# A change to a kernel

A Trainium2 kernel in Tile. Each change is traced through the code before it is run; then its result is given, and at the end why.

## The inputs

From the reference program:

~~~python
kernel_name = 'mk_pixart_seq_d1_seqx_r4_8f379d'
~~~

The reference program's inputs, by name, type and shape:

~~~text
x: float32 [8, 512, 256]
cond_1024: float32 [8, 256]
ctx_1024: float32 [8, 64, 256]
L0_xcond_ln_gamma: float32 [256]
L0_xcond_ln_beta: float32 [256]
L0_xcond_Wq: float32 [256, 256]
L0_xcond_Wk: float32 [256, 256]
L0_xcond_Wv: float32 [256, 256]
L0_xcond_router_W: float32 [768, 3]
L0_xcond_router_b: float32 [3]
L0_xcond_e_w1: float32 [3, 768, 512]
L0_xcond_e_b1: float32 [3, 512]
L0_xcond_e_w2: float32 [3, 512, 256]
L0_xcond_e_b2: float32 [3, 256]
L0_xcond_gate_w1: float32 [768, 256]
L0_xcond_gate_b1: float32 [256]
L0_xcond_gate_w2: float32 [256, 256]
L0_xcond_gate_b2: float32 [256]
L0_xcond_out_w: float32 [256, 256]
L0_xcond_out_b: float32 [256]
~~~

## The kernel

This version passes the check below. Parts that the changes do not touch are left out, as marked.

~~~python
from contextlib import ExitStack
import concourse.bass as bass
import concourse.tile as tile
from concourse import mybir
from concourse.masks import make_identity
from concourse._compat import with_exitstack
F32 = mybir.dt.float32
AF = mybir.ActivationFunctionType
ALU = mybir.AluOpType
AX = mybir.AxisListType
PSUM = bass.MemoryType.PSUM
@with_exitstack
# ... lines 13 to 36 left out
):
    nc = tc.nc
    P = 128
    B, T, H = x.shape
    CT = context.shape[1]
    E, C3, RH = e_w1.shape
    KH = H // P
    NT = T // P
    RC = RH // P
# ... lines 46 to 49 left out
    ED = E - 1
    NP = B // 2
    LN_EPS = 1e-5
    SCALE = float(H) ** -0.5
    const = ctx.enter_context(tc.tile_pool(name="const", bufs=1))
    dram = ctx.enter_context(tc.tile_pool(name="dram", bufs=2, space=bass.MemoryType.DRAM))
    setup = ctx.enter_context(tc.tile_pool(name="setup", bufs=2))
    xpool = ctx.enter_context(tc.tile_pool(name="xpool", bufs=2))
    npool = ctx.enter_context(tc.tile_pool(name="npool", bufs=2))
    work = ctx.enter_context(tc.tile_pool(name="work", bufs=2))
# ... lines 60 to 63 left out
    def bank(i, name):
        ps = psum.tile([P, 512], F32, tag=f"b{i}", name=name)
        bank_of[ps.name] = i
        return ps
# ... lines 68 to 79 left out
    def gpsimd_behind(column):
        nc.gpsimd.tensor_copy(behind_t, column)
# ... lines 82 to 84 left out
    TB = 32
    NH = T // 2
    NJ = NH // TB
    SIDES = [(i, h) for i in range(2) for h in range(2)]
# ... lines 89 to 94 left out
    def load_x(b):
# ... lines 96 to 141 left out
    for src, n in (
        (e_b1.rearrange("e (c p) -> (e c) p", p=P), NE),
        (gate_b1.rearrange("(c p) -> c p", p=P), KH),
        (ln_gamma.rearrange("(c p) -> c p", p=P), KH),
        (ln_beta.rearrange("(c p) -> c p", p=P), KH),
        (gate_b2.rearrange("(c p) -> c p", p=P), KH),
# ... lines 148 to 168 left out
    S1, S2, S4 = range(3)
    def load_first(g, part):
        src, n = (e_w1[g], RH) if g < E else (gate_w1, H)
# ... lines 172 to 177 left out
    def load_anchor(g):
        src = e_w1[g] if g < E else gate_w1
        nc.sync.dma_start(wa[g], rows_of(src[anchor, :]))
    def combine(a, sums, add):
        (a11, a12), (a21, a22) = a
        s1, s2, s4 = sums
        add(s1, a21, a22, ALU.add)
        add(s2, s1, a11, ALU.subtract)
        add(a21, a11, a21, ALU.subtract)
        add(s4, a12, s2, ALU.subtract)
# ... lines 188 to 209 left out
    QB = 32
# ... lines 211 to 229 left out
        for _ in range(n):
# ... lines 231 to 272 left out
        ps = bank(1, "ps_kq").rearrange("p (m n) -> p m n", n=H)
# ... lines 274 to 282 left out
        ps = bank(1 - m, f"ps_m_{m}")
# ... lines 284 to 289 left out
    def keep_keys(m):
        first = m0[:, m * B : (m + 1) * B]
# ... lines 292 to 298 left out
    def router_anchor():
        ps = bank(1, "ps_rb")
# ... lines 301 to 304 left out
        for k in range(KH):
            nc.tensor.matmul(
                ps[:ED, :B], rw2[:, k, :ED], beta_c[:, k : k + 1].to_broadcast([P, B]),
                start=False, stop=(k == KH - 1),
            )
        dst = rrow.rearrange("e (i j) -> e j i", i=2)
        src = ps[:ED, :B].rearrange("e (j i) -> e j i", i=2)
        nc.scalar.activation(dst, src, AF.Identity, bias=rb_c[:, 0:1])
    def store_router_anchor():
        nc.gpsimd.dma_start(rbd.rearrange("i j e -> e (i j)"), rrow)
    def load_router_column():
        nc.gpsimd.dma_start(
            rw_all.rearrange("p d e -> p (d e)"),
            router_W[:H, :].rearrange("d e -> (d e)").partition_broadcast(P),
        )
        nc.gpsimd.dma_start(gamma_all, ln_gamma.partition_broadcast(P))
    def router_column():
        nc.gpsimd.tensor_tensor(gg, rw_all[:, :, ED], rw_all[:, :, 0], ALU.subtract)
        nc.gpsimd.tensor_tensor(gg, gg, gamma_all, ALU.mult)
    def spread_router_bias():
        for i in range(2):
            nc.gpsimd.dma_start(
                rbias[row_half(i), :, :].rearrange("p j e -> p (j e)"),
                rbd[i].rearrange("j e -> (j e)").partition_broadcast(CT),
            )
    def store_router_rows(j):
        S["vrd", j] = dram.tile([2, ED, CT], F32, tag="vrd", name=f"vrd_{j}")
        for i in range(2):
            nc.gpsimd.dma_start(
                S["vrd", j][i].rearrange("e c -> c e"), S["vw", j][row_half(i), R0:]
            )
    def spread_router_rows(j):
        vrd = S.pop(("vrd", j))
        S["vr", j] = work.tile([P, ED, 2, TB], F32, tag="vr", name=f"vr_{j}", bufs=1)
        for i in range(2):
            nc.gpsimd.dma_start(
                S["vr", j][row_half(i), :, :, :].rearrange("p e g c -> p (e g c)"),
                vrd[i].rearrange("e c -> (e c)").partition_broadcast(CT),
            )
    abias = const.tile([P, NCH, B], F32, tag="abias", name="abias")
    ar = {}
    def turned(ps, rows_of_k, weights, first):
        for k in range(KH):
            w = weights[:, k, :].rearrange("p (c i f) -> p i c f", i=P // QB, f=QB)
            for i in range(P // QB):
                dst = ps[i * QB : (i + 1) * QB, first : first + weights.shape[2] // (P // QB)]
                nc.tensor.matmul(
                    dst.rearrange("p (c f) -> p c f", f=QB), rows_of_k[:, k, :], w[:, i, :, :],
                    start=(k == 0), stop=(k == KH - 1),
                )
    def anchor_rows(g):
        ps = bank(3, "ps_ar_e")[:, : KH * QB]
        turned(ps, condT, wa[g], 0)
        ar[g] = setup.tile([P, KH * QB], F32, tag="ar", name="ar_e", bufs=1)
        nc.vector.transpose(ar[g], ps)
    def late_anchors():
        ps = bank(7, "ps_ar")
# ... lines 362 to 364 left out
        blocks = work.tile([P, KH, T], F32, tag="xg", name="ar_blocks", bufs=1)[:, 0, :]
        n = E * P + KH * QB
        nc.vector.transpose(blocks[:, :n], ps[:, :n])
        for g in range(E):
            ar[g] = blocks[:, g * P : (g + 1) * P]
        ar["b2"] = blocks[:, E * P : n]
    def anchor_columns(g):
        n = RC if g < E else KH
        cs = slice(g * RC, g * RC + n)
        nc.vector.tensor_tensor(
            abias[:, cs, :],
            ar[g].rearrange("p (c b) -> p c b", b=QB)[:, :, :B],
            b1_c[:, cs].unsqueeze(2).to_broadcast([P, n, B]),
            ALU.add,
# ... lines 379 to 384 stand in the diff
    ow_sb = const.tile([P, KH, H], F32, tag="ow_sb", name="ow_sb")
    gw2_sb = const.tile([P, KH, H], F32, tag="gw2_sb", name="gw2_sb")
    gw2s = const.tile([P, 3, P], F32, tag="gw2s", name="gw2s")
    w2 = {}
    def load_blocks(dst, src, halved=0):
        for k, plane in enumerate(dst):
            for i in range(P // TB):
                lo = k * P + i * TB
                n = NH if k * (P // TB) + i < halved else T
                for t in range(0, T, n):
                    nc.sync.dma_start(
                        plane[i * TB : (i + 1) * TB, t : t + n].rearrange("r (j c) -> r j c", c=TB),
                        src[t : t + n, lo : lo + TB].rearrange("(j r) c -> r j c", r=TB),
                    )
    def late_scratch():
        scr = scratch(1, 1, "scr_wa")
        wa[1], wa[2] = by_k(scr[:, :HK], RH), by_k(scr[:, HK:], RH)
    def load_second(e):
        if e + 1 < E:
# ... lines 404 to 412 stand in the diff
        if u == 0:
            w2["T"] = [
                work.tile([P, T], F32, tag="r22", name="w2T_0", bufs=1),
                work.tile([P, 2, NJ, TB], F32, tag="w", name="w2T_1", bufs=1).rearrange(
                    "p g j c -> p (g j c)"
                ),
            ]
        for k in range(KH):
            nc.vector.transpose(
                w2["T"][u % 2][:, k * H : (k + 1) * H], w2[e][k][:, i * P : (i + 2) * P]
            )
    def second_layer(u):
        e, i = u // 2, 2 * (u % 2)
        ps = bank((4, 6, 7, 3)[u % 4], f"ps_w2o_{u}")
        for d in range(2):
            for k in range(KH):
                c = k * H + d * P
                nc.tensor.matmul(
                    ps[:, d * H : (d + 1) * H], w2["T"][u % 2][:, c : c + P], ow_sb[:, k, :],
                    start=(k == 0), stop=(k == KH - 1),
                )
        c = e * RC + i
# ... lines 435 to 440 stand in the diff
            [[a[:, :, k, i, :] for k in range(2)] for i in range(2)],
            [w2s[:, s, e * RC // 2 : (e + 1) * RC // 2, :] for s in (S1, S2, S4)],
            nc.gpsimd.tensor_tensor,
        )
    def second_bias():
        nc.vector.tensor_copy(b2o, ar["b2"].rearrange("p (i e) -> p i e", e=QB)[:, :, :E])
        for i in range(KH):
            nc.vector.tensor_scalar(
                b2o[:, i, 1:], b2o[:, i, 1:], b2o[:, i, 0:1], None, ALU.subtract
            )
        nc.vector.tensor_tensor(b2o[:, :, 0], b2o[:, :, 0], ob_c, ALU.add)
    S = {}
    def statistics(b, t0, t1):
        j, i = b // 2, b % 2
        if b % 2 == 0 and t0 == 0:
            S["mv", j] = work.tile([P, 2, NT, nc.vector.BN_AGGR_DIM], F32, tag="mv", name=f"mv_{j}")
            S["sd", j] = work.tile([P, 2, NT], F32, tag="sd", name=f"sd_{j}")
        for t in range(t0, t1):
            st = work.tile([P, nc.vector.BN_STATS_DIM], F32, tag="st", name=f"st_{b}_{t}")
            nc.vector.bn_stats(st, x_sb[b][:, t, :])
            nc.vector.bn_aggr(S["mv", j][:, i, t, :], st)
    def deviation(j, i):
        nc.scalar.activation(S["sd", j][:, i, :], S["mv", j][:, i, :, 1], AF.Sqrt, bias=eps_t)
    def normalize(b, t0=0, t1=NT):
        mv, sd = (S[n, b // 2][:, b % 2] for n in ("mv", "sd"))
        if t0 == 0:
            S["rstd", b] = work.tile([P, NT], F32, tag="rstd", name=f"rstd_{b}")
# ... lines 468 to 470 left out
        for t in range(t0, t1):
            nc.vector.tensor_scalar(
                xn[:, t, :], x_sb[b][:, t, :], mv[:, t, 0:1], rstd[:, t : t + 1], ALU.subtract, ALU.mult
            )
        S["xn", b] = xn
    def scale_x(dst, k, src, vector):
        if vector:
            nc.vector.tensor_scalar(
                dst, src, gamma_c[:, k : k + 1], beta_c[:, k : k + 1], ALU.mult, ALU.add
            )
        else:
            nc.scalar.activation(
                dst, src, AF.Identity, bias=beta_c[:, k : k + 1], scale=gamma_c[:, k : k + 1]
            )
    def transpose_x(b):
        S["nxT", b] = npool.tile([P, KH, T], F32, tag="nxT", name=f"nxT_{b}")
        for k in range(KH):
            pt = misc(f"pt_x_{b}_{k}")
            for t in range(NT):
# ... lines 490 to 493 left out
    def logits(j):
        if ("lg", j) not in S:
            S["lg", j] = work.tile([P, E, NJ], F32, tag="lg", name=f"lg_{j}")
            nc.gpsimd.memset(S["lg", j][:, 0, :], 0.0)
        return S["lg", j]
    def router_part(b, t0=0, t1=NT):
        j, a = b // 2, b % 2
        lg = logits(j)
        junk = work.tile([P, H], F32, tag="pv", name=f"junk_{b}", bufs=1)
        sums = lg[:, 2, a * NT : (a + 1) * NT]
        if j == 0:
            if t0 == 0:
                S["ls", b] = work.tile([P, NT], F32, tag="ls", name=f"ls_{b}")
            sums = S["ls", b]
        for t in range(t0, t1):
            nc.vector.scalar_tensor_tensor(
                junk, S["xn", b][:, t, :], 1.0, gg, ALU.mult, ALU.mult, accum_out=sums[:, t : t + 1]
            )
        if j == 0 and t1 == NT:
# ... lines 513 to 523 left out
    def regroup_x(b):
        xg = work.tile([P, KH, T], F32, tag="xg", name=f"xg_{b}", bufs=1)
        load_blocks([xg[:, k, :] for k in range(KH)], S["xd", b // 2][b % 2])
        S["xg", b] = xg
    def transpose_blocks(b):
        xg = S.pop(("xg", b))
# ... lines 530 to 534 left out
    def combine_x(j, engine, ts=range(4)):
        b11, b21, b12, b22 = (S["nxT", 2 * j + i][:, k, :] for i in range(2) for k in range(KH))
        if 0 in ts:
            S["T", j] = work.tile([P, 3, T], F32, tag="T", name=f"T_{j}", bufs=1)
        t1, t2, t4 = (S["T", j][:, i, :] for i in range(3))
        t3 = b12
        for i, (dst, p, q) in enumerate(((t1, b12, b11), (t2, b22, t1), (t3, b22, b12), (t4, b21, t2))):
# ... lines 542 to 544 left out
        ps = misc(f"ps_s_{j}")
# ... lines 546 to 556 left out
    def exponents(j):
        ps = S.pop(("ps_s", j))
# ... lines 559 to 568 left out
        if j == 0:
            nc.vector.tensor_tensor(w, w, by_token(mx), ALU.subtract)
            nc.scalar.activation(w, w, AF.Exp, scale=SCALE)
            return
        nmx = work.tile([P, NJ], F32, tag="nmx", name=f"nmx_{j}")
        nc.vector.tensor_scalar_mul(nmx, mx, -SCALE)
        for t in range(NJ):
            nc.scalar.activation(
                w[:, :, t, :], w[:, :, t, :], AF.Exp, bias=nmx[:, t : t + 1], scale=SCALE,
# ... lines 578 to 583 left out
    def by_token(a):
        return a.unsqueeze(1).unsqueeze(3).to_broadcast([P, 2, NJ, TB])
    def softmax(j):
        w, sm = S["w", j], S.pop(("sm", j))
        rs = work.tile([P, NJ], F32, tag="rs", name=f"rs_{j}")
        nc.vector.reciprocal(rs, sm)
        nc.vector.tensor_tensor(w, w, by_token(rs), ALU.mult)
    def turn_weights(j):
        wT, w = work.tile([P, T], F32, tag="wT", name=f"wT_{j}", bufs=1), S["w", j]
        S["wT", j] = wT
        nc.vector.transpose(wT, w.rearrange("p g j c -> p (g j c)"))
        for i, h in SIDES:
            nc.vector.transpose(
                wT[side(i, 1 - h), h * NH : (h + 1) * NH],
                w[side(i, h), 1 - h, :, :].rearrange("p j c -> p (j c)"),
            )
    def evidence_logits(j):
        w, vr = S["w", j], S["vr", j]
        S["le", j] = le = work.tile([P, ED, NJ], F32, tag="le", name=f"le_{j}")
        for e in range(ED):
            pv = work.tile([P, 2, NJ, TB], F32, tag="pv", name=f"pv_{j}_{e}", bufs=1)
            nc.vector.tensor_tensor(
                pv, w, vr[:, e, :, :].unsqueeze(2).to_broadcast([P, 2, NJ, TB]), ALU.mult
# ... lines 607 to 610 left out
    def router_logits(j):
        lg, le = S["lg", j], S.pop(("le", j))
        nc.vector.tensor_tensor(
            lg[:, 1:, :], lg[:, 1:, :], rbias[:, j, :].unsqueeze(2).to_broadcast([P, ED, NJ]), ALU.add
        )
        nc.vector.tensor_tensor(lg[:, 1:, :], le, lg[:, 1:, :], ALU.add)
        mx = work.tile([P, NJ], F32, tag="rmx", name=f"rmx_{j}")
        nc.vector.tensor_reduce(mx, lg.rearrange("p e j -> p j e"), AX.X, ALU.max)
        nc.vector.tensor_tensor(
            lg, lg, mx.unsqueeze(1).to_broadcast([P, E, NJ]), ALU.subtract
        )
    def router_exp(j):
        S["ex", j] = work.tile([P, E, NJ], F32, tag="ex", name=f"ex_{j}")
        nc.scalar.activation(S["ex", j], S.pop(("lg", j)), AF.Exp)
    pr = const.tile([P, TB], F32, tag="pr", name="pr")
    nc.gpsimd.memset(pr, 0.0)
    def router(j):
        ex = S.pop(("ex", j))
        sm = work.tile([P, NJ], F32, tag="rsm", name=f"rsm_{j}")
        nc.vector.tensor_reduce(sm, ex.rearrange("p e j -> p j e"), AX.X, ALU.add)
        rs = work.tile([P, NJ], F32, tag="rrs", name=f"rrs_{j}")
        nc.vector.reciprocal(rs, sm)
        nc.vector.tensor_tensor(
            pr[:, : E * NJ].rearrange("p (e j) -> p e j", j=NJ),
            ex, rs.unsqueeze(1).to_broadcast([P, E, NJ]), ALU.mult,
        )
    def spread_probabilities(j):
        n = E * NJ
        prT = work.tile([P, TB], F32, tag="prT", name=f"prT_{j}", bufs=1)
        nc.vector.transpose(prT, pr)
        pd = dram.tile([len(SIDES), E * NH], F32, tag="pd", name=f"pd_{j}")
        for q, (i, h) in enumerate(SIDES):
# ... lines 643 to 654 stand in the diff
        if ("vw", j) not in S and j > JS:
            S["vw", j] = w1[:, KH, :]
        elif ("vw", j) not in S:
            S["vw", j] = work.tile([P, R0 + ED], F32, tag="vw", name=f"vw_{j}", bufs=1)
        n0, n1 = (g * RH, (g + 1) * RH) if g < E else (G0, R0 + ED)
        vw = S["vw", j][:, n0:n1]
        ps = misc(f"ps_vw_{j}_{g}")[:, : n1 - n0]
        for k in range(KH):
            nc.tensor.matmul(
                ps,
                vT[:, k, j * 2 * CT : (j + 1) * 2 * CT],
                w1[:, KH + k, n0:n1],
                start=(k == 0),
                stop=(k == KH - 1),
            )
        copy(vw, ps)
        if whole and g < E:
            value_differences(j, g)
    def value_differences(j, g):
        odd = (w1[:, KH, :] if j > JS else S["vw", j])[CT:, g * RH : (g + 1) * RH]
        odd = odd.rearrange("p (q i c) -> p q i c", i=2, c=P)
        nc.vector.tensor_tensor(odd[:, :, 0, :], odd[:, :, 0, :], odd[:, :, 1, :], ALU.subtract)
    JS = NP - 2
    late_v = {}
    def block_rows(n):
        ctx_of = [slice((JS + i) * 2 * CT, (JS + i + 1) * 2 * CT) for i in range(2)]
        v = [[vT[:, k, ctx_of[i]] for k in range(KH)] for i in range(2)]
        free = [vT[:, k, i * P : (i + 1) * P] for k in range(KH) for i in range(2)]
        if n is None:
            (a11, a12), (a21, a22) = v
            s1, s2, s4, s3 = free
            for dst, p, m, op in (
                (s1, a21, a22, ALU.add), (s2, s1, a11, ALU.subtract),
                (s3, a11, a21, ALU.subtract), (s4, a12, s2, ALU.subtract),
            ):
                nc.vector.tensor_tensor(dst, p, m, op)
# ... lines 691 to 694 left out
    def block_columns(part):
        if part not in late_v:
            if part == 0:
                c0, n = 0, RH
                t4 = const.tile([P, RH], F32, tag="late_t4", name="late_t4")
                ts = ow_sb.rearrange("p k n -> p (k n)"), mr[:, :, : B // 2, :], t4
            else:
                c0, n = 2 * RH, RH // 2
# ... lines 703 to 706 left out
            late_v[part] = w, ts
        return late_v[part]
    def like(a, b):
        return a.rearrange("p (k n) -> p k n", k=KH) if len(b.shape) > 2 else a
    def late_difference(part, n):
        ((b11, b12), (b21, b22)), ts = block_columns(part)
        t1, t2, t4 = (t.rearrange("p k b c -> p k (b c)") if len(t.shape) > 3 else t for t in ts)
        dst, p, m = ((t1, b12, b11), (t2, b22, t1), (b12, b22, b12), (t4, b21, t2))[n]
        wide = next((a for a in (dst, p, m) if len(a.shape) > 2), dst)
        nc.vector.tensor_tensor(like(dst, wide) if len(dst.shape) == 2 else dst,
                                *(like(a, wide) if len(a.shape) == 2 else a for a in (p, m)), ALU.subtract)
    def late_product(part, n, ps, start=False):
        ((b11, b12), (b21, b22)), ts = block_columns(part)
        t1, t2, t4 = (t.rearrange("p k b c -> p k (b c)") if len(t.shape) > 3 else t for t in ts)
        rhs = {1: b11, 2: b21, 3: b22, 4: t4, 5: t1, 6: t2, 7: b12}[n]
        product(like(ps, rhs), block_rows(n), rhs, start)
    def late_homes(part):
        (c0, n) = (0, RH) if part == 0 else (2 * RH, RH // 2)
        first, second = S["vw", JS], w1[:, KH, :]
        return [a[:, c0 + i * n : c0 + (i + 1) * n] for a in (first, second) for i in range(2)]
    def late_values(part, banks):
# ... lines 728 to 731 left out
        def first():
# ... lines 733 to 746 left out
        def fourth():
            late_product(part, 4, u)
            nc.scalar.copy(late_homes(part)[2], u)
            late_product(part, 3, z)
            plus(late_homes(part)[1], z)
            for g in (0, 1) if part == 0 else (2,):
                value_differences(JS, g)
        return first, second, third, fourth
    GROUPS = (NE // 2, *range(NE // 2))
    U, Z, Y = {}, {}, {}
    last_half, finished = {}, {}
    def product(ps, lhsT, rhs, start=False):
        return nc.tensor.matmul(ps, lhsT, rhs, start=start, stop=True, skip_group_check=not start)
    def half_product(ps, lhsT, rhs, half, start, ts):
        prior_half, prior = last_half.get(ps.name, (half, None))
        if prior_half == half or start:
            ins = product(ps[:, ts], lhsT, rhs, start)
        else:
# ... lines 765 to 769 left out
            group = f"half_{tag}_{finished[tag][1]}"
# ... lines 771 to 773 left out
            ins = product(ps[:, ts], lhsT, rhs, start)
# ... lines 775 to 778 left out
    def chunk(n, i, d):
# ... lines 780 to 782 left out
        return S["h", i, c // RC][:, c % RC, :]
    def silu(j, n, i, d, src=None):
        c = 2 * GROUPS[n] + d
        h = chunk(n, i, d)
        nc.scalar.activation(
            h, h if src is None else src, AF.Silu, bias=abias[:, c, 2 * j + i : 2 * j + i + 1]
        )
    def add(n, i, d, part):
        h = chunk(n, i, d)
        nc.vector.tensor_tensor(h, h, part, ALU.add)
    def keep_part(n, i, d, part):
        nc.scalar.copy(chunk(n, i, d), part)
    def hidden(j, q, k, i):
        return S["h", i, 2 * q // RC][:, (2 * q + k) % RC, :]
    def nx_factors(j, n, which):
        return nx_operands(j, n, which)[1:]
    def nx_operands(j, n, which):
        q = GROUPS[n]
        c = 2 * q
        A, Bx, T_ = S["nxT", 2 * j], S["nxT", 2 * j + 1], S["T", j]
        def a(k, d):
            return w1[:, k, (c + d) * P : (c + d + 1) * P]
        dst, lhsT, rhs = {
            1: (U, a(0, 0), A[:, 0, :]),
            2: (Y, a(1, 0), A[:, 1, :]),
            3: (Z, ws[:, S4, q, :], Bx[:, 1, :]),
            4: (U, a(1, 1), T_[:, 2, :]),
            5: (Z, ws[:, S1, q, :], T_[:, 0, :]),
            6: (U, ws[:, S2, q, :], T_[:, 1, :]),
            7: (U, a(0, 1), Bx[:, 0, :]),
        }[which]
        return dst.get(n), lhsT, rhs
    def nx_product(j, n, which, start=False):
        product(*nx_operands(j, n, which), start=start)
    def weigh_chunk(j, m, i, d):
        q = GROUPS[m]
        if d is None:
            b12 = hidden(j, q, 0, 1)
# ... lines 821 to 827 stand in the diff
            for step in steps.get(point, ()):
                step()
        for i in range(2):
            for k in range(KH):
                S["hg", i, k] = hpool.tile([P, T], F32, tag=f"hg{i}{k}", name=f"hg_{2 * j + i}_{k}")
        U[n], Z[n], Y[n] = (bank(i, f"ps_{u}_{j}_{n}") for i, u in ((0, "u"), (2, "z"), (3, "y")))
        nx_product(j, n, 1, True)
        keep_part(n, 0, 0, U[n])
        run(1)
        nx_product(j, n, 5, True)
        keep_part(n, 1, 1, Z[n])
        run(5)
        nx_product(j, n, 2, True)
        nx_product(j, n, 6)
        keep_part(n, 1, 0, U[n])
        run(6)
        nx_product(j, n, 3)
        run(3)
        nx_product(j, n, 7)
        run("sums")
        add(n, 1, 1, U[n])
        run(7)
    SLOTS = (
        "Y.0 W.0 | vw",
        "P2.2 P5.2 | r a00.0",
# ... lines 853 to 857 left out
        "P2.3 P5.1 | st1.0 s10.0 st1.1 s01.0",
        "Y.2 P1.2 | st1.2",
        "P2.1 V.2 | st1.3 k00.2 g0 dev",
        "P6.1 P2.2 | g1",
        "P1.3 P3.2 | a00.2",
        "P6.2 P6.1 | g2 g3",
        "P3.2 P1.3 | k10.1 nm0.0",
        "Y.1 P5.3 | nm0.1 k00.3 nm0.2",
        "P5.1 Z.3 | nm0.3 xd0 s00.2 nm1.0 nm1.1",
        "Y.3 P6.2 | k11.1 nm1.2 nm1.3 xd1 xb0 xg xb1",
        "P7.1 P2.1 | w00.2 k10.2 lg0.0",
        "P5.3 P2.3 | a10.2",
        "P6.3 P7.1 | a00.1 s10.2 a00.3 k11.3",
        "P7.2 V.1 | a11.1 s00.1",
        "P1.4 P6.3 | w10.2 s00.3 w00.1",
        "Y.4 P7.2 | s11.1 w00.3 k10.3",
        "P1.6 P1.4 | a11.2",
        "U.1 P3.3 | w11.1 s11.2 lg0.1 k00.4",
# ... lines 876 to 878 left out
        "P6.4 P3.1 | s01.1 lg1.2 lg1.3",
        "P7.3 P4.2 | w01.1",
        "P3.1 P6.4 | df.2 s01.2",
        "P6.6 P7.3 | w01.2 k10.4 a10.1",
        "P3.3 P5.6 | a11.3 s10.1",
        "P1.5 P6.6 | a10.3 s11.3 w10.1",
        "P7.4 Z.6 | s10.3 w11.3 k10.6",
        "P2.4 P1.5 | w10.3",
        "P4.3 P5.5 | df.1 k00.5 df.3",
        "U.3 P2.4 | v0",
# ... lines 889 to 892 left out
        "P2.5 P7.6 | k10.5 k11.5 vs",
        "Y.5 P3.6 | a11.6",
# ... lines 895 to 898 left out
        "U.6 P3.5 | k11.4 a11.5",
# ... lines 900 to 908 left out
    LATE = (
# ... lines 910 to 913 left out
    HOME = {
# ... lines 915 to 1032 left out
    def half_layers(j):
        slots, late, home = (SLOTS, LATE, HOME) if j else (SLOTS_0, LATE_0, HOME_0)
        W = {}
        banks_of = {"U": U, "V": Z, "Y": Y, "Z": Z, "W": W}
        def target(kind, n):
            role = kind[0] if kind[0] != "P" else nx_role(kind)
            dst = banks_of[role]
# ... lines 1040 to 1047 left out
        def half(token, k):
            kind, n = token.split(".")
            n = int(n)
            dst, start = target(kind, n)
# ... lines 1052 to 1061 left out
        b0 = 2 * j + 2
# ... lines 1063 to 1136 left out
        for slot in slots:
# ... lines 1138 to 1148 left out
    TOP, BOTTOM = row_half(0), row_half(1)
    LOW, HIGH = slice(0, NH), slice(NH, T)
    def inner_tiles():
        first, second = (xpool.tile([P, NT, H], F32, tag="x", name=f"inner_{i}") for i in range(2))
        first, second = (t.rearrange("p t h -> p (t h)") for t in (first, second))
# ... lines 1154 to 1166 left out
    def inner_weights(steps):
        wide, narrow = S["wi"]
        add = nc.vector.tensor_tensor
        for p, step in steps:
            a11, a12, a21, a22 = inner_factors(p)
            s1, s4 = wide[TOP, p - 2], wide[BOTTOM, p - 2]
            s2 = narrow[TOP if p == 2 else BOTTOM]
# ... lines 1174 to 1194 left out
    def inner_x(j, steps):
        x2, x3 = (S["nxT", 2 * j + i][:, 1, :] if ("nxT", 2 * j + i) in S else None for i in range(2))
        c1, c2, c3 = S["in"]
        sub = lambda dst, p, q: nc.vector.tensor_tensor(dst, p, q, ALU.subtract)
        todo = {
# ... lines 1200 to 1218 left out
        def a(v):
            q = 2 * m + v
            return w1[:, 1, 2 * q * P : (2 * q + 1) * P] if p == 2 else ws[:, S4, q, :]
# ... lines 1222 to 1231 left out
    def last_half_layers(j):
# ... lines 1233 to 1259 left out
        def products(kind, n, part):
# ... lines 1261 to 1282 left out
            else:
                m, p = int(n), int(kind[1])
                s, half, ts = {
                    "I": ((5, 0, HIGH), (1, 0, LOW))[part], "J": (6, p - 2, LOW), "K": (7, 0, LOW),
                }[kind[0]]
                run_half(f"I{p}.{m}", half, *inner_product(j, p, m, s), ts)
        def quarters(p, m):
            return S["h", p - 2, m].rearrange("p r (a t) -> p (r a) t", t=NH)
        def step(token):
# ... lines 1292 to 1301 left out
            if kind[:2] in ("cA", "ms", "va", "vb"):
                p = int(kind[2])
                key, h = f"I{p}.{n}", quarters(p, n)
                if kind[0] == "c":
                    nc.scalar.copy(h[:, 0::5, :], read(key).rearrange("p (a t) -> p a t", t=NH))
                elif kind[0] == "m":
                    nc.gpsimd.memset(h[:, 4, :], 0.0)
                elif kind[1] == "a":
                    nc.vector.tensor_tensor(h[:, 1, :], read(key)[:, LOW], h[:, 5, :], ALU.add)
                else:
                    u3 = read(key)[:, LOW].unsqueeze(1).to_broadcast([P, 2, NH])
                    nc.vector.tensor_tensor(h[:, 4:6, :], u3, h[:, 4:6, :], ALU.add)
# ... lines 1314 to 1327 left out
            elif kind[0] == "a":
                role = {"a00": "Y", "a11": "U", "a10": "Z"}[kind]
                add(n, int(kind[1]), int(kind[2]), read(f"{role}.{n}"))
            else:
                i, d = int(kind[1]), int(kind[2])
                src = {"s01": "U"}.get(kind) if not n else {"s00": "Y", "s10": "X", "s01": "U"}.get(kind)
                silu(j, n, i, d, None if src is None else read(f"{src}.{n}"))
        for e in range(E):
            for i in range(2):
                S["h", i, e] = h_tile(i, e, f"h_{2 * j + i}_{e}")
        for token in ORDER_3.split():
            step(token)
        S["late", j] = [lambda t=tokens: [step(x) for x in t.split()] for tokens in LATE_3]
    gate_sums = {}
    def gate_differences(j, steps=range(4)):
        (b11, b12), (b21, b22) = [[S["hg", i, k] for i in range(2)] for k in range(2)]
        if 0 in steps:
            gate_sums[j] = [
                work.tile([P, T], F32, tag=tag, name=f"g_{name}_{j}", bufs=n)
                for name, tag, n in (("t2", "r21", 1), ("t3", "yb", 2), ("t4", "yb", 2))
            ]
        t2, t3, t4 = gate_sums[j]
        todo = ((b12, b12, b11), (t2, b22, b12), (t3, t2, b11), (t4, b21, t2))
# ... lines 1351 to 1358 stand in the diff
        hg = [[S["hg", i, k] for i in range(2)] for k in range(2)]
        (b11, b12), (b21, b22) = hg
        gw = [[gw2_sb[:, k, i * P : (i + 1) * P] for k in range(2)] for i in range(2)]
        def scratch_x(tag):
            return work.tile([P, T], F32, tag=tag, name=f"g_{tag}_{j}", bufs=1)
        def gate(k, i, src, part=None):
            if part is not None:
# ... lines 1366 to 1371 stand in the diff
        product(u, gw[0][0], b11, start=True)
        product(z, gw2s[:, S1, :], b12, start=True)
        finish, finish_silu, weigh_last = S.pop(("late", j))
        finish()
        nc.scalar.copy(g1, u)
        nc.scalar.copy(g22, z)
        run("first")
        spares(6, 7, 4)
        product(y, gw[0][1], b21, start=True)
        product(u, gw2s[:, S2, :], t2)
        nc.scalar.copy(g2, u)
        finish_silu()
        gate(0, 0, g1, y)
        run("second")
        product(z, gw2s[:, S4, :], b22)
        gate(0, 1, g2, z)
        run("third")
        run("values")
        product(u, gw[1][0], t3)
# ... lines 1391 to 1399 stand in the diff
            for q in range(NQ):
                product(ps, lhs(q), hidden(j, q, k, i), start=start and q == 0)
        def combo(s):
            return lambda q: w2s[:, s, q, :]
        def subtract(dst, other):
            (k, i), (k2, i2), (k3, i3) = dst, *other
            for e in range(E):
                d, p, m = (
                    S["h", ii, e].rearrange("p (q k) t -> p q k t", k=2)[:, :, kk, :]
                    for kk, ii in ((k, i), (k2, i2), (k3, i3))
                )
                nc.vector.tensor_tensor(d, p, m, ALU.subtract)
# ... lines 1412 to 1423 stand in the diff
            nc.vector.tensor_tensor(r, r, ps, ALU.add)
        def store(yb, i, row, ts, queues):
            rows_out = out[2 * j + row, ts, :].rearrange("(j r) c -> r j c", r=TB)
            for m in range(P // TB):
                lo = i * P + m * TB
                queues[m % len(queues)].dma_start(
                    rows_out[:, :, lo : lo + TB],
                    yb[m * TB : (m + 1) * TB, ts].rearrange("r (j c) -> r j c", c=TB),
                )
        def finish(r, ps, i, row):
            yb = work.tile([P, T], F32, tag="yb", name=f"yb_{2 * j + row}_{i}")
            nc.vector.tensor_tensor(r, r, ps, ALU.add)
            nc.vector.tensor_tensor(r, r, S["hg", row, i], ALU.mult)
            nc.vector.transpose(yb, r)
            nc.gpsimd.tensor_tensor(yb, yb, S["xb", 2 * j + row][:, i, :], ALU.add)
            store(yb, i, row, slice(0, T), (nc.sync,))
        def finish_early(r, i, row):
            xb = S["xb", 2 * j + row][:, i, :]
            yb = work.tile([P, T], F32, tag="yb", name=f"yb_{2 * j + row}_{i}")
            nc.vector.transpose(yb, xb)
            nc.vector.tensor_tensor(r, r, S["hg", row, i], ALU.mult)
            nc.vector.tensor_tensor(r, r, yb, ALU.add)
        def gated(ps, i, row, ts):
            g = S["hg", row, i][:, ts]
            nc.vector.tensor_tensor(g, ps, g, ALU.mult)
            return g
        def finish_late(r, ps, i, row):
            g = gated(ps, i, row, slice(0, T))
# ... lines 1452 to 1457 stand in the diff
        ug = u
        u, y, z = (bank(i, f"ps_{n}2_{j}") for i, n in ((1, "u"), (3, "y"), (5, "z")))
        experts(u, lambda q: a(q, 0, 0), 0, 0, start=True)
        product(ug, gw[1][1], t4)
        gate(1, 0, ug)
        keep(r11, u)
        run("P1")
        experts(z, combo(S1), 0, 1, start=True)
        subtract((0, 1), ((1, 1), (0, 1)))
        keep(r22, z)
# ... lines 1468 to 1487 stand in the diff
            run("P4")
            return
        def turn_rest(r):
            rest = work.tile([P, 2, NT, P], F32, tag="xg", name="rest", bufs=1)
            for n, part in enumerate((S["hg", 0, 0], r)):
                pt = misc(f"pt_rest_{n}")
                for t in range(NT):
                    ts = slice(t * P, (t + 1) * P)
                    nc.tensor.transpose(pt[:, ts], part[:, ts], ident)
                nc.scalar.copy(rest[:, n, :, :].rearrange("p t c -> p (t c)"), pt)
            return rest
        def token_experts(ps, t):
            for q in range(NQ):
                product(ps, hidden(j, q, 1, 0)[:, t * P : (t + 1) * P], a(q, 0, 1), start=q == 0)
        def finish_rows(y, rest, ps, t, queue):
            nc.vector.tensor_tensor(y, ps, rest[:, 0, t, :], ALU.mult)
            nc.vector.tensor_tensor(y, y, rest[:, 1, t, :], ALU.add)
            queue.dma_start(out[2 * j, t * P : (t + 1) * P, :P], y)
        subtract((0, 1), ((1, 0), (0, 1)))
        experts(z, combo(S4), 1, 1)
        finish_early(r11, 0, 0)
        finish_early(r21, 1, 0)
        finish(r12, z, 0, 1)
        experts(u, lambda q: a(q, 1, 0), 0, 0)
        finish(r22, u, 1, 1)
        rest = turn_rest(r11)
        experts(u, lambda q: a(q, 1, 1), 0, 1)
        tokens = [bank(b, f"ps_tokens_{b}")[:, :P] for b in (2, 0, 5, 3)]
        for t in range(NT):
            token_experts(tokens[t], t)
        finish_late(r21, u, 1, 0)
        y = work.tile([P, NT, P], F32, tag="yb", name="y_rows")
        for t in range(NT):
            finish_rows(y[:, t, :], rest, tokens[t], t, nc.sync if t % 2 else nc.scalar)
    with tc.manual_schedule(engines=None):
# ... lines 1523 to 1528 left out
        for dst, src in late_rows:
            nc.scalar.dma_start(dst, src)
        nc.sync.dma_start(wq_sb, rows_of(Wq))
        load_table(AF.Sqrt)
        load_x(0)
        load_x(1)
# ... lines 1535 to 1550 left out
        statistics(0, 0, NT)
# ... lines 1552 to 1554 left out
        statistics(1, 0, NT)
# ... lines 1556 to 1587 left out
        def end_softmax():
            sum_weights(0)
            softmax(0)
            gpsimd_behind(S["w", 0][:, 0, 0, 0:1])
# ... lines 1592 to 1607 left out
        for j in range(NP):
            within, between = {}, {}
            def put(where, n, step, *args):
                where.setdefault(n, []).append(lambda: step(*args))
            spares(7, 5)
            if j == 0:
                spares(4, 5, 1)
                copies = []
                def value_product(g):
                    value_weights(0, g, lambda *args: copies.append(args), False)
                def copy_values():
                    nc.scalar.copy(*copies.pop(0))
# ... lines 1620 to 1624 left out
                put(within, 3, copy_values)
                put(within, "sums", end_softmax)
                put(within, 7, value_product, 2)
                put(within, 7, copy_values)
                put(within, 7, end_setup)
            elif j < JS:
                put(within, 3, value_weights, j, 1, nc.scalar.copy, False)
            elif j == JS:
                first, second, third, fourth = late_values(1, (6, 5, 7))
                put(within, 1, first)
                put(within, 5, second)
                put(within, 6, lambda third=third: third()())
                put(within, 7, fourth)
# ... lines 1638 to 1645 stand in the diff
                    put(between, "third", inner_weights, ((3, 3), (3, 4)))
                    put(between, "P1", inner_x, j + 1, ("x1",))
                put(between, "begin", transpose_blocks, b0)
                put(between, "gate", regroup_x, b1)
                put(between, "values", value_weights, j + 1, E)
                put(between, "begin", store_router_rows, j + 1)
                put(between, "begin", spread_router_rows, j + 1)
                put(between, "P8", transpose_blocks, b1)
                if j == JS:
                    put(between, "P8", inner_x, j + 1, ("x4",))
                    put(between, "P5", inner_x, j + 1, ("d1", "d2", "d3", "d4", "x2", "x3"))
                if j + 1 == JS:
                    put(between, "P6", lambda: late[1]())
                put(between, "P6", scores, j + 1)
                if j + 1 == JS:
                    put(between, "P6", lambda: late.append(late[2]()))
                put(between, "P6", exponents, j + 1)
                if j + 1 == JS:
                    put(between, "P6", lambda: late.pop()())
                    for n in range(4):
                        put(between, "P6", late_difference, 1, n)
                put(between, "P6", combine_x, j + 1, nc.gpsimd)
                if j + 1 < JS:
                    put(between, "P6", value_weights, j + 1, 2)
                elif j + 1 == JS:
                    def late_start():
                        late[:] = late_values(0, (0, 2, 4))
                    put(between, "P1", late_start)
                    put(between, "P5", lambda: late[0]())
                put(between, "P7", softmax, j + 1)
                if j + 1 < JS:
                    put(between, "P7", value_weights, j + 1, 0)
                put(between, "P7", evidence_logits, j + 1)
                put(between, "P7", router_logits, j + 1)
                if j + 1 == JS:
                    put(between, "P7", lambda: late[3]())
                put(between, "P3", turn_weights, j + 1)
                put(between, "P3", router_exp, j + 1)
            gate_layer(j, within)
            (half_layers if j + 1 < NP else last_half_layers)(j)
            outputs(j, between)
# ... lines 1687 to 1694 left out
def kernel(**inputs):
# ... lines 1696 to 1702 left out
    for name in _INS:
        a = _np.ascontiguousarray(inputs[name])
        arrays[f"in_{name}_dram"] = a
        args.append(nc.dram_tensor(f"in_{name}_dram", a.shape, _mybir.dt.from_np(a.dtype), kind="ExternalInput").ap())
    for i, (shape, dtype) in enumerate(_OUTS):
        dt = _mybir.dt.from_np(_np.dtype(dtype))
        args.append(nc.dram_tensor(f"out_{i}_dram", shape, dt, kind="ExternalOutput").ap())
# ... lines 1710 to 1714 left out
~~~

## The check

Each version is built for the chip and then run in the instruction-level simulator with its race detector on. The run must end, and the outputs must be finite and agree with the reference within bounds. A version can fail by a data race, a semaphore race, a deadlock, NaN or inf, wrong values, a read of memory that it has not written, or a refusal by the build. The simulator fills memory that was never written with NaN and refuses most reads of bytes that still belong to an earlier tile. Tile gives a tile its slot at its first write; tiles of one tag take their slots in the order in which the code first writes them, while other ready work may be reordered; a deadlock over slots is found when the kernel is built.

## Change 1, to the kernel above

~~~diff
--- before.py
+++ after.py
@@ -379,6 +379,8 @@
         )
     w2o = const.tile([P, NE, H], F32, tag="w2o", name="w2o")
     w2s = const.tile([P, 3, NE // 2, P], F32, tag="w2s", name="w2s")
+    HC = P // 2
+    wsub = const.tile([P, 2, 3, E, HC], F32, tag="wsub", name="wsub")
     b2o = const.tile([P, KH, E], F32, tag="b2o", name="b2o")
     b2T = const.tile([P, KH, QB], F32, tag="b2T", name="b2T")
     nc.gpsimd.memset(b2T, 0.0)
@@ -404,9 +406,8 @@
             block = xpool.tile([P, KH, RH], F32, tag="xb", name=f"w2_{e}")
             w2[e] = [block[:, k, :] for k in range(KH)]
         else:
-            w2[e] = [
-                work.tile([P, RH], F32, tag=tag, name=f"w2_{e}_{tag}", bufs=1) for tag in ("r11", "r12")
-            ]
+            block = wsub.rearrange("p a s e c -> p (a s e c)")
+            w2[e] = [block[:, k * RH : (k + 1) * RH] for k in range(KH)]
         load_blocks(w2[e], e_w2[e])
     def transpose_second(u):
         e, i = u // 2, 2 * (u % 2)
@@ -435,6 +436,54 @@
         nc.scalar.copy(w2o[:, c : c + 2, :].rearrange("p c n -> p (c n)"), ps)
         if i:
             combine_second(e)
+        if u == 2 * E - 1:
+            for p in (2, 3):
+                combine(sub_weights(p), sub_sums(p), nc.gpsimd.tensor_tensor)
+    def sub_weights(p):
+        if p == 3:
+            w = w2s[:, S4].rearrange("p (e v) c -> p v e c", v=2)
+        else:
+            w = w2o[:, 1::2, (p == 4) * P : (p == 4) * P + P].rearrange("p (e v) c -> p v e c", v=2)
+        return [[w[:, v, :, i * HC : (i + 1) * HC] for v in range(2)] for i in range(2)]
+    def sub_sums(p):
+        return [wsub[:, p == 3, s] for s in (S1, S2, S4)]
+    def sub_blocks(j, p):
+        k, i = {2: (1, 0), 3: (1, 1), 4: (0, 1)}[p]
+        return [
+            [[S["h", i, e][:, 2 * v + k, t * NH : (t + 1) * NH] for e in range(E)] for t in range(2)]
+            for v in range(2)
+        ]
+    def sub_temps(j):
+        if j == JS:
+            rest = late_v[0][1][2]
+            chunks = [S["vw", j][:, c * NH : (c + 1) * NH] for c in range(7)]
+        else:
+            tiles = [xpool.tile([P, NT, H], F32, tag="x", name=f"sub_{j}_{n}") for n in range(2)]
+            chunks = [t[:, c, :] for t in tiles for c in range(NT)]
+            rest = None
+        assert NH == H
+        last = work.tile([P, KH, T], F32, tag="xg", name=f"sub_{j}", bufs=1).rearrange("p k t -> p (k t)")
+        chunks += [last[:, c * NH : (c + 1) * NH] for c in range(4)]
+        if rest is not None:
+            chunks.append(rest[:, :NH])
+        S["sub", j] = {
+            p: [chunks[6 * n + E * t : 6 * n + E * t + E] for t in range(2)] for n, p in enumerate((3, 2))
+        }
+    def sub_step(j, p, n):
+        (b11, b12), (b21, b22) = sub_blocks(j, p)
+        t1, t2 = S["sub", j][p]
+        dst, a, b = {1: (t1, b12, b11), 2: (t2, b22, t1), 3: (b12, b22, b12), 4: (b21, b21, t2)}[n]
+        for e in range(E):
+            nc.gpsimd.tensor_tensor(dst[e], a[e], b[e], ALU.subtract)
+    def sub_operands(j, p, n):
+        (a11, a12), (a21, a22) = sub_weights(p)
+        s1, s2, s4 = sub_sums(p)
+        (b11, b12), (b21, b22) = sub_blocks(j, p)
+        t1, t2 = S["sub", j][p]
+        return {
+            1: (a11, b11), 2: (a12, b21), 3: (s4, b22), 4: (a22, b21),
+            5: (s1, t1), 6: (s2, t2), 7: (a21, b12),
+        }[n]
     def combine_second(e):
         a = w2o[:, e * RC : (e + 1) * RC, :].rearrange("p (q k) (i c) -> p q k i c", k=2, i=2)
         combine(
@@ -643,12 +692,19 @@
             nc.gpsimd.dma_start(
                 pd[q].rearrange("(n c) -> n c", c=TB), prT[q * TB : q * TB + n, :]
             )
-        S["pb", j] = work.tile([P, 2, 2, E, NH], F32, tag="pb", name=f"pb_{j}", bufs=1)
+        first = [work.tile([P, T], F32, tag=f"r1{i + 1}", name=f"pb0_{j}_{i}", bufs=1) for i in range(2)]
+        rest = work.tile([P, 2, 2, ED, NH], F32, tag="pb", name=f"pb_{j}", bufs=1)
+        for i in range(2):
+            nc.gpsimd.dma_start(by_side(first[i]), pd[2 * i : 2 * i + 2, :NH].partition_broadcast(P))
         for i in range(2):
             nc.gpsimd.dma_start(
-                S["pb", j][:, i].rearrange("p h e t -> p h (e t)"),
-                pd[2 * i : 2 * i + 2].partition_broadcast(P),
-            )
+                rest[:, i].rearrange("p h e t -> p h (e t)"),
+                pd[2 * i : 2 * i + 2, NH:].partition_broadcast(P),
+            )
+        S["pb", j] = first, rest
+    def probabilities(j, i, e):
+        first, rest = S["pb", j]
+        return rest[:, i, :, e - 1, :] if e else by_side(first[i])
     def by_side(flat):
         return flat.rearrange("p (h t) -> p h t", h=2)
     def value_weights(j, g, copy=nc.scalar.copy, whole=True):
@@ -821,7 +877,7 @@
             nc.vector.tensor_tensor(b12, b12, hidden(j, q, 0, 0), ALU.subtract)
         else:
             h = by_side(hidden(j, q, d, i))
-            nc.vector.tensor_tensor(h, h, S["pb", j][:, i, :, 2 * q // RC, :], ALU.mult)
+            nc.vector.tensor_tensor(h, h, probabilities(j, i, 2 * q // RC), ALU.mult)
     def gate_layer(j, steps):
         n = 0
         def run(point):
@@ -1351,8 +1407,12 @@
         for n in steps:
             dst, p, m = todo[n]
             nc.vector.tensor_tensor(dst, p, m, ALU.subtract)
+    SUB_BANKS = ((0, 2, 7), (6, 7, 2), (0, 2, 4))
     def outputs(j, steps):
         last = j == NP - 1
+        if last:
+            (a11, _), (a21, _) = sub_weights(2)
+            nc.gpsimd.tensor_tensor(a21, a11, a21, ALU.subtract)
         def run(point):
             for step in steps.get(point, ()):
                 step()
@@ -1366,6 +1426,10 @@
                 nc.vector.tensor_tensor(hg[k][i], src, part, ALU.add)
                 src = hg[k][i]
             nc.scalar.activation(hg[k][i], src, AF.Sigmoid, bias=gb2_c[:, k : k + 1])
+        if not last:
+            sub_temps(j)
+            for n in (1, 2):
+                sub_step(j, 3, n)
         t2, t3, t4 = gate_sums.pop(j)
         g1, g2, g22 = scratch_x("r11"), scratch_x("r12"), scratch_x("r22")
         u, z, y = (bank(i, f"ps_g{n}_{j}") for n, i in (("u", 0), ("z", 2), ("y", 4)))
@@ -1391,9 +1455,11 @@
         gate(1, 1, g22, u)
         run("begin")
         weigh_last()
+        if not last:
+            for n in (1, 2):
+                sub_step(j, 2, n)
         run("gate")
         NQ = NE // 2
-        pb = S["pb", j]
         def a(q, i, k):
             return w2o[:, 2 * q + k, i * P : (i + 1) * P]
         def experts(ps, lhs, k, i, start=False):
@@ -1412,12 +1478,12 @@
         def bias_sum(role, i, row):
             r = work.tile([P, T], F32, tag=role, name=f"{role}_{j}", bufs=1)
             nc.scalar.activation(
-                by_side(r), pb[:, row, :, 1, :], AF.Identity, bias=b2o[:, i, 0:1],
+                by_side(r), probabilities(j, row, 1), AF.Identity, bias=b2o[:, i, 0:1],
                 scale=b2o[:, i, 1:2],
             )
             for e in range(2, E):
                 nc.vector.scalar_tensor_tensor(
-                    by_side(r), pb[:, row, :, e, :], b2o[:, i, e : e + 1], by_side(r), ALU.mult, ALU.add
+                    by_side(r), probabilities(j, row, e), b2o[:, i, e : e + 1], by_side(r), ALU.mult, ALU.add
                 )
             return r
         def keep(r, ps):
@@ -1452,6 +1518,53 @@
             nc.vector.tensor_tensor(r, r, g, ALU.add)
             nc.vector.transpose(g, r)
             store(g, i, row, slice(0, T), (nc.scalar, nc.sync))
+        def split_products(r2, r3, y, z):
+            chains = {p: bank(b, f"ps_sub{p}_{j}") for p, b in zip((2, 3), SUB_BANKS[j])}
+            fifth = bank(SUB_BANKS[j][2], f"ps_sub5_{j}")
+            g2, g3, rest = (hidden(j, q, 0, 0) for q in range(3))
+            home = {
+                (2, 2): y[TOP, LOW], (2, 3): y[TOP, HIGH], (2, 4): y[BOTTOM, LOW], (2, 5): y[BOTTOM, HIGH],
+                (3, 2): z[TOP, LOW], (3, 3): z[TOP, HIGH], (3, 4): z[BOTTOM, LOW],
+                (3, 5): fifth[BOTTOM, HIGH],
+                **{(2, n): chains[2][BOTTOM, LOW] for n in (1, 6, 7)},
+                **{(3, n): chains[3][TOP, LOW] for n in (1, 6, 7)},
+            }
+            fresh = {(2, 1), (3, 1), (2, 2), (2, 3), (2, 4), (2, 5), (3, 5)}
+            def pair(*which):
+                todo = [(home[w], *sub_operands(j, *w), w in fresh) for w in which]
+                for e in range(E):
+                    for ps, lhs, rhs, first in todo:
+                        product(ps, lhs[:, e, :], rhs[e], start=first and e == 0)
+            def both(dst):
+                return dst.rearrange("p (h t) -> p h t", h=2)
+            def twice(src):
+                return src.unsqueeze(1).to_broadcast([HC, 2, NH])
+            u2, u3 = home[2, 1], home[3, 1]
+            pair((2, 1), (2, 2))
+            nc.scalar.copy(g2[TOP, LOW], u2)
+            sub_step(j, 2, 4)
+            pair((2, 5), (3, 1))
+            nc.scalar.copy(rest[TOP, LOW], home[2, 5])
+            nc.scalar.copy(g3[TOP, LOW], u3)
+            pair((2, 6), (3, 2))
+            nc.scalar.copy(g2[TOP, HIGH], u2)
+            sub_step(j, 3, 4)
+            pair((3, 5), (3, 6))
+            nc.scalar.copy(g3[TOP, HIGH], u3)
+            nc.scalar.copy(rest[BOTTOM, HIGH], home[3, 5])
+            nc.scalar.copy(rest[TOP, HIGH], home[3, 5])
+            pair((2, 7), (3, 3))
+            nc.scalar.copy(both(g2[BOTTOM, :]), twice(u2))
+            add = nc.vector.tensor_tensor
+            add(r2, r2, g2, ALU.add)
+            add(r2[TOP, HIGH], r2[TOP, HIGH], rest[TOP, LOW], ALU.add)
+            pair((2, 4), (3, 7))
+            nc.scalar.copy(both(g3[BOTTOM, :]), twice(u3))
+            add(r3[:, HIGH], r3[:, HIGH], rest[:, HIGH], ALU.add)
+            add(r3, r3, g3, ALU.add)
+            pair((3, 4), (2, 3))
+            finish(r2, y, 0, 0)
+            finish(r3, z, 0, 1)
         r11, r22, r12, r21 = (
             bias_sum(f"r{i + 1}{row + 1}", i, row) for i, row in ((0, 0), (1, 1), (0, 1), (1, 0))
         )
@@ -1468,20 +1581,19 @@
         run("P8")
         subtract((0, 0), ((0, 1), (0, 0)))
         run("P5")
+        if not last:
+            sub_step(j, 3, 3)
         experts(u, combo(S2), 0, 1)
         keep(r12, u)
         gpsimd_behind(r12[:, 0:1])
         run("P6")
-        if j + 1 < NP:
-            experts(y, lambda q: a(q, 0, 1), 1, 0, start=True)
-            finish(r11, y, 0, 0)
-            run("P2")
+        if not last:
             subtract((0, 1), ((1, 0), (0, 1)))
+            sub_step(j, 2, 3)
             experts(u, lambda q: a(q, 1, 0), 0, 0)
             finish(r22, u, 1, 1)
             run("P7")
-            experts(z, combo(S4), 1, 1)
-            finish(r12, z, 0, 1)
+            split_products(r11, r12, y, z)
             run("P3")
             experts(u, lambda q: a(q, 1, 1), 0, 1)
             finish(r21, u, 1, 0)
@@ -1638,8 +1750,8 @@
             if j + 1 < NP:
                 b0, b1 = 2 * j + 2, 2 * j + 3
                 if j + 2 < NP:
-                    put(between, "begin", load_x, b0 + 2)
-                    put(between, "begin", load_x, b1 + 2)
+                    put(between, "P3", load_x, b0 + 2)
+                    put(between, "P3", load_x, b1 + 2)
                 else:
                     put(between, "first", inner_weights, ((3, 1), (2, 1), (2, 2), (2, 4)))
                     put(between, "second", inner_weights, ((3, 2), (2, 3)))
~~~

### Trace

1. The hunks, in order.
   - Setup: new const tile `wsub` [P,2,3,E,HC]; the last expert's `w2[e]` moves from tags r11/r12 into it.
   - `second_layer`: at `u == 2 * E - 1` it calls `combine(sub_weights(p), sub_sums(p), ...)` for p in (2, 3), on w2o, w2s and wsub. New helpers `sub_*` use tag x, tag xg, `vw` and `late_t4`.
   - `spread_probabilities`: the e=0 probabilities move to tags r11/r12; pb shrinks to ED experts. `weigh_chunk` and `bias_sum` go through `probabilities`.
   - `outputs`: `if last:` subtraction on `sub_weights(2)`; calls of `sub_temps` and `sub_step`; `split_products` with `SUB_BANKS`; the y chain of experts and `experts(z, combo(S4), 1, 1)` leave the non-last branch, along with `run("P2")`.
   - Driver: `load_x` moves from "begin" to "P3".

2. Sizes. `SUB_BANKS` has three rows for the non-last j, so NP = 4, JS = 2. The index `6 * n + E * t` fits E = 3. `assert NH == H` with KH = 2 gives H = 256, T = 512, NT = 4. The step `i = 2 * (u % 2)` with two u per expert gives RC = 4, RH = 512, NE = 12, NQ = 6. wsub is 2·3·3·64 = 1152 floats, 4608 bytes; the pb tile drops from 12288 to 8192 bytes. Net growth is 512 bytes; the full total cannot be formed.

3. Does the last expert's weight block fit wsub? `block[:, k * RH : (k + 1) * RH]` reaches 1024 of 1152 columns. The sums overwrite it only at u = 5, in `second_layer`, after `transpose_second` has read it; both are accesses of one tile, which the dependency tracking orders. This place closes.

4. Probabilities in r11/r12. `first[i]` is 512 floats, and `by_side` gives (h, t) with 256 each; the source `pd[2i:2i+2, :NH]` has the same [2, 256]. `rest` takes columns NH onward, 512 per side, as ED·NH. Index `e - 1` runs over 0 and 1. Shapes agree.
   Could `scratch_x("r11")` in `outputs` take the slot while a weighing still reads `first`? Expert 0 belongs to q = 0, 1, that is n = 1, 2 in `GROUPS`. The printed slots weigh n = 1 and 2 early (w00.2, w10.2, w11.1, w01.2). `weigh_last` runs after `g1` is written, but its chunks lie in left-out lines. No printed line shows it reading e = 0.

5. Temporaries. For j < JS, two "x" tiles give 8 chunks and the xg tile 4, so 12 chunks for 2 products × 2 × E. For j = JS, 7 + 4 + 1 = 12. Moving `load_x` to P3 puts its first write of an "x" tile behind the sub tiles' first writes, in code order, and `split_products`, their last reader, precedes `run("P3")`. That order is consistent.

6. `split_products` banks. u, y, z hold banks 1, 3, 5; the chains use (0,2,7), (6,7,2), (0,2,4), disjoint from those. Does a `start` destroy another open group? The Trainium skill's PSUM page states that first_mm clears the written bits of the whole bank in the quadrants written, not the data. In y, `(2,2)` finishes in TOP/LOW before `(2,3)` starts in TOP/HIGH; `(2,5)` finishes in BOTTOM before `(2,4)` starts. Finished groups lose bits only. In z, the pieces for p = 3, `(3,2)`, `(3,3)` and `(3,4)`, have no start; `(3,5)`, which has one, sits in its own bank `fifth`. Closed.
   The ScalarE copies move between partitions 0 and 64 with 64-partition operands, on quadrant boundaries; matmul outputs of 64 columns start at 0 or 64.

7. Which weights does `combine` change? Its body includes `add(a21, a11, a21, ALU.subtract)`, an in-place write. For p = 3, `sub_weights` returns views of `w2s[:, S4]`: a[i][v] is the [P, 3, 64] view of rows q = 2e + v, columns 64i to 64i+63. So a21 is q = 0, 2, 4, columns 64 to 127. After u = 5 these columns of S4 hold a11 − a21, where a11 is columns 0 to 63 of the same q. For p = 2, a21 is `w2o` rows c = 1, 5, 9, columns 64 to 127, also replaced by a difference.

8. Who reads the changed weights? In the non-last branch, `sub_operands` uses a21 only as factor 7, with `b12` turned by step 3 into b22 − b12. That matches the difference form. The old reads `a(q, 0, 1)` for y and `combo(S4)` for z have gone from that branch.

9. The last pair, j = 3, keeps the undivided path. `token_experts` reads `a(q, 0, 1)`, which is w2o rows 2q + 1, columns 0 to 127. The new `if last:` block does `(a11, _), (a21, _) = sub_weights(2)` and a21 = a11 − a21, which gives a11 − (a11 − a21) = a21. That array is restored up to rounding, before the reads, on the same tile.

10. The last pair also executes `experts(z, combo(S4), 1, 1)`, where `combo` returns `w2s[:, s, q, :]` for q = 0 to 5, all 128 columns. Is `w2s[:, S4]` restored as well? The block names only p = 2. The whole of `outputs` is printed between the kernel and the diff, and no other line there writes w2s; the setup combine is the last printed write to it.
    By hand: q = 0, columns 64..127 give a11 − a21 instead of a21; q = 1 is untouched; q = 2 and q = 4 are wrong likewise. These columns are the output partitions 64 to 127 of z.

11. Effect. z then goes through `finish(r12, z, 0, 1)`: it is added to r12, multiplied by the gate, transposed and stored for row 2·3 + 1 = 7, i = 0. Output columns 64 to 127 of batch 7 receive three of six weight blocks with a difference in place of the value. The wrong terms are finite and of the size of the true ones, so this is not a rounding matter. The reads are of written bytes and ordered by dependencies, so no race, NaN or stale read comes from this.

12. Weighing. The left-out placing of tokens and steps leaves some risk over slots in r11/r12 and the banks, but no printed line shows a cycle or an illegal operand. The S4 fault is met on every schedule: setup rewrites a quarter of S4 for the split product and only p = 2 is turned back for the last pair. The forecast is a run that ends with finite but wrong values in the last pair's output.

Verdict before the run: it gives wrong values (chance of passing: 6 in 100).

### Result

The version deadlocked.

~~~text
DeadlockException: Deadlock detected!
Tile xg_3_1088 (needed by I-1089, InstDMACopy from kernel.py::397) is waiting for a slot of tag 'xg' of pool 'work' (bufs=1); all of that tag's slots are held by sub_0_1032.
If the tiles on a line above must be live at the same time, raise bufs= for their tag or give some of them another tag.
  line 1822, in kernel: with _tile.TileContext(nc) as tc:
~~~

## Why change 1 failed

Another version passed the same check. Against the failing version (the hunks that bear on the fault; 3 others are left out):

~~~diff
--- before.py
+++ after.py
@@ -462,13 +462,14 @@
             chunks = [t[:, c, :] for t in tiles for c in range(NT)]
             rest = None
         assert NH == H
-        last = work.tile([P, KH, T], F32, tag="xg", name=f"sub_{j}", bufs=1).rearrange("p k t -> p (k t)")
-        chunks += [last[:, c * NH : (c + 1) * NH] for c in range(4)]
         if rest is not None:
             chunks.append(rest[:, :NH])
-        S["sub", j] = {
-            p: [chunks[6 * n + E * t : 6 * n + E * t + E] for t in range(2)] for n, p in enumerate((3, 2))
-        }
+        S["sub", j] = {3: [chunks[:E], chunks[E : 2 * E]]}
+        return chunks[2 * E :]
+    def more_temps(j, chunks):
+        last = work.tile([P, KH, T], F32, tag="xg", name=f"sub_{j}", bufs=1).rearrange("p k t -> p (k t)")
+        chunks = chunks + [last[:, c * NH : (c + 1) * NH] for c in range(4)]
+        S["sub", j][2] = chunks[:E], chunks[E : 2 * E]
     def sub_step(j, p, n):
         (b11, b12), (b21, b22) = sub_blocks(j, p)
         t1, t2 = S["sub", j][p]
@@ -1411,8 +1412,9 @@
     def outputs(j, steps):
         last = j == NP - 1
         if last:
-            (a11, _), (a21, _) = sub_weights(2)
-            nc.gpsimd.tensor_tensor(a21, a11, a21, ALU.subtract)
+            for p in (2, 3):
+                (a11, _), (a21, _) = sub_weights(p)
+                nc.gpsimd.tensor_tensor(a21, a11, a21, ALU.subtract)
         def run(point):
             for step in steps.get(point, ()):
                 step()
@@ -1427,7 +1429,7 @@
                 src = hg[k][i]
             nc.scalar.activation(hg[k][i], src, AF.Sigmoid, bias=gb2_c[:, k : k + 1])
         if not last:
-            sub_temps(j)
+            chunks = sub_temps(j)
             for n in (1, 2):
                 sub_step(j, 3, n)
         t2, t3, t4 = gate_sums.pop(j)
@@ -1455,9 +1457,6 @@
         gate(1, 1, g22, u)
         run("begin")
         weigh_last()
-        if not last:
-            for n in (1, 2):
-                sub_step(j, 2, n)
         run("gate")
         NQ = NE // 2
         def a(q, i, k):
@@ -1582,17 +1584,25 @@
         subtract((0, 0), ((0, 1), (0, 0)))
         run("P5")
         if not last:
+            more_temps(j, chunks)
+            for n in (1, 2):
+                sub_step(j, 2, n)
             sub_step(j, 3, 3)
         experts(u, combo(S2), 0, 1)
-        keep(r12, u)
-        gpsimd_behind(r12[:, 0:1])
+        if last:
+            keep(r12, u)
+        else:
+            u2 = work.tile([P, T], F32, tag="yb", name=f"u2_{j}")
+            nc.scalar.copy(u2, u)
+        gpsimd_behind((r12 if last else u2)[:, 0:1])
         run("P6")
         if not last:
             subtract((0, 1), ((1, 0), (0, 1)))
             sub_step(j, 2, 3)
             experts(u, lambda q: a(q, 1, 0), 0, 0)
-            finish(r22, u, 1, 1)
+            keep(r22, u)
             run("P7")
+            keep(r12, u2)
             split_products(r11, r12, y, z)
             run("P3")
             experts(u, lambda q: a(q, 1, 1), 0, 1)
~~~

The `xg` tag has `bufs=1`. In `S["sub", j]`, p = 2 receives chunks 6 to 11. Chunks 8 to 11 lie in the `xg` tile, so `sub_step(j, 2, 1)` writes it through `t1[2]`, and `sub_step(j, 2, 2)` writes chunks 9 to 11. Both stand after `weigh_last()`, so `sub_0` takes the only slot there. Its last readers, `(2, 5)` and `(2, 6)`, are in `split_products`, after `run("P7")`.

The next line, `run("gate")`, calls `regroup_x` for b1 = 3. Its `load_blocks` writes `xg_3`, the DMA that the message names. `transpose_blocks` of b1 reads `xg_3` at "P8", ahead of `split_products` in the code. The load therefore waits for products written later. Likely these wait behind the work of "P8" and "P6" on `xg_3`. The message names the tag and both tiles, but not that closing edge.

The deciding rule comes from the stated check: one tag's tiles take slots in the code's order of first writes. The repair moves the tile to `more_temps`, and the p = 2 steps with it, behind `run("P5")`, hence after `xg_3`'s reader at "P8". `chunks = sub_temps(j)` carries the spare pieces there. The inversion is removed, so this is a cure.

On a chip. The build stops while the instructions are being ordered, so no program exists and nothing reaches a chip.

The trace in hindsight. Step 5 failed. It counted the twelve chunks, then tested slot order for the "x" tiles only; "That order is consistent" was never tested for `tag="xg"` with `bufs=1`. The printed lines sufficed: `put(between, "gate", regroup_x, b1)` and `put(between, "P8", transpose_blocks, b1)` put another `xg` tile's whole life between the first write of `sub_j` and its last read in `split_products`. Step 12's "no printed line shows a cycle" repeats the omission. Its forecast of a run that ends, its claim that the S4 fault is met on every schedule, and the verdict of wrong values were therefore false: the build stopped first.

In the passing kernel there was no `sub_` tile: `regroup_x` of b1 found the slot free once `transpose_blocks` of b0 had read its tile at "begin".

The S4 fault of steps 9 to 11 follows from the printed code: only `sub_weights(2)` was turned back. It was not run, because the build stopped first. The passing version does not have it; its loop `for p in (2, 3)` restores both. The other recounted numbers hold: 4608 bytes for `wsub`, 512 net, banks disjoint from 1, 3, 5.

To carry over. When a change borrows a single-slot tag for a temporary, look on the step list for any other tile of that tag that is written or read between the temporary's first write and its last read. Do this for each tag the temporary spans, including steps queued under names such as "gate" and "P8".
